# A change to a kernel

A Trainium2 kernel in raw Bass. Each change is traced through the code before it is run; then its result is given, and at the end why.

## The inputs

From the reference program:

~~~python
kernel_name = 'mk_seq_preln_d1_jaxref_r8_4cb5c0'
_drawn_inputs = setup_inputs
def setup_inputs(seed: int=0):
    np.random.seed(seed)
    _w = jnp.asarray
    def _L0_attn_setup():
        import jax, jax.numpy as jnp
        import numpy as np
        HEADS = 16
        DIM_HEAD = 64
        EPS = 1e-08
        key = jax.random.key(seed)
        ks = jax.random.split(key, 5)
        B, N, D = (2, 256, 128)
        inner = HEADS * DIM_HEAD
        return {'x': jax.random.normal(ks[0], (B, N, D), jnp.float32), 'Wq': jax.random.normal(ks[1], (D, inner), jnp.float32) * D ** (-0.5), 'Wkv': jax.random.normal(ks[2], (D, 2 * inner), jnp.float32) * D ** (-0.5), 'Wo': jax.random.normal(ks[3], (inner, D), jnp.float32) * inner ** (-0.5), 'bo': jax.random.normal(ks[4], (D,), jnp.float32) * 0.02}
    _L0_attn_in = _L0_attn_setup()
    def _L0_ffn_setup():
        import jax, jax.numpy as jnp
        import numpy as np
        E, H, I = (8, 128, 64)
        NG, TKG, TOPK = (4, 2, 4)
        SCALE = 2.5
        def _mlp(x, wg, wu, wd):
            return jax.nn.silu(x @ wg) * (x @ wu) @ wd
        key = jax.random.key(seed)
        ks = jax.random.split(key, 8)
        s = 0.02
        return {'hidden_states': jax.random.normal(ks[0], (32, 32, H), jnp.float32), 'gate_w': jax.random.normal(ks[1], (E, H), jnp.float32) * np.float32(np.sqrt(2.0 / H)), 'correction_bias': jnp.zeros((E,), jnp.float32), 'Wg': jax.random.normal(ks[2], (E, H, I), jnp.float32) * s, 'Wu': jax.random.normal(ks[3], (E, H, I), jnp.float32) * s, 'Wd': jax.random.normal(ks[4], (E, I, H), jnp.float32) * s, 'Wg_s': jax.random.normal(ks[5], (H, I), jnp.float32) * s, 'Wu_s': jax.random.normal(ks[6], (H, I), jnp.float32) * s, 'Wd_s': jax.random.normal(ks[7], (I, H), jnp.float32) * s}
    _L0_ffn_in = _L0_ffn_setup()
    _d = {'L0_attn_x': _L0_attn_in['x'], 'L0_attn_Wq': _L0_attn_in['Wq'], 'L0_attn_Wkv': _L0_attn_in['Wkv'], 'L0_attn_Wo': _L0_attn_in['Wo'], 'L0_attn_bo': _L0_attn_in['bo'], 'L0_ffn_gate_w': _L0_ffn_in['gate_w'], 'L0_ffn_correction_bias': _L0_ffn_in['correction_bias'], 'L0_ffn_Wg': _L0_ffn_in['Wg'], 'L0_ffn_Wu': _L0_ffn_in['Wu'], 'L0_ffn_Wd': _L0_ffn_in['Wd'], 'L0_ffn_Wg_s': _L0_ffn_in['Wg_s'], 'L0_ffn_Wu_s': _L0_ffn_in['Wu_s'], 'L0_ffn_Wd_s': _L0_ffn_in['Wd_s']}
    _x0 = _d['L0_attn_x']
    _d['L0_attn_x'] = jax.random.normal(jax.random.fold_in(jax.random.key(seed), 1), (4, 1024, 128), dtype=_x0.dtype)
    del _x0
    return _d
def setup_inputs(seed=0):
    import zlib
    import numpy as np
    out = dict(_drawn_inputs(seed))
    spreads = {'L0_ffn_correction_bias': (0.0, 0.8)}
    factors = {'L0_attn_bo': 2.799,
     'L0_ffn_gate_w': 8.0,
     'L0_ffn_Wg': 8.0,
     'L0_ffn_Wu': 8.0,
     'L0_ffn_Wd': 8.0,
     'L0_ffn_Wg_s': 8.0,
     'L0_ffn_Wu_s': 8.0,
     'L0_ffn_Wd_s': 8.0}
    for name, (base, spread) in spreads.items():
        noise = np.random.default_rng([zlib.crc32(name.encode()), seed]).standard_normal(out[name].shape)
        drawn = base * np.exp(spread * noise) if base else spread * noise
        out[name] = jnp.asarray(drawn.astype(out[name].dtype))
    for name, factor in factors.items():
        out[name] = (out[name] * factor).astype(out[name].dtype)
    return out
~~~

## The kernel

This version passes the check below. Parts that the changes do not touch are left out, as marked.

~~~python
from contextlib import ExitStack
import concourse.bass as bass
from concourse import mybir
from concourse.alu_op_type import AluOpType as ALU
F32 = mybir.dt.float32
F32R = mybir.dt.float32r
ACT = mybir.ActivationFunctionType
AX = mybir.AxisListType
P = 128
BANK = 512
LN_EPS = 1e-5
DEN_EPS = 1e-8
TOPK_EPS = 1e-20
ROUTED_SCALE = 2.5
# ... lines 15 to 21 stand in the diff
UNITS = (("q", 0), ("q", 1), ("project", 0), ("k", 0), ("k", 1), ("v", 0), ("v", 1), ("project", 1))
LATER_X = {0: ((1, 0, False),), 1: ((1, 1, False),), 2: ((2, 0, False), (2, 1, True)), 3: ((3, 0, False),),
           7: ((3, 1, True),)}
PARTS = (("q", 0), ("q", 1), ("k", 0), ("k", 1))
FIRST_PARTS = (("k", 0), ("k swap", 0), ("q", 1), ("q swap", 1), ("q", 0), ("q swap", 0), ("k", 1))
MASKED = -3.0e38
ROWS_AFTER = (24, 26, 31)
HIGH_T = (0, 1, 3, 4)
EXTRAS = {(19, 3): ("turn", 0), (19, 6): ("turn", 1), (20, 1): ("logits", 0), (20, 3): ("turn", 2),
          (20, 5): ("turn", 3), (20, 6): ("logits", 1), (22, 2): ("weights", 0), (24, 1): ("weights", 1),
          (26, 6): ("turn", 4), (27, 1): ("turn", 5), (27, 3): ("logits", 2), (29, 3): ("weights", 2)}
STATISTICS = {(17, 0): range(0, 3), (17, 1): range(3, 6), (17, 3): range(6, 9), (17, 4): range(9, 12),
# ... lines 34 to 42 left out
for _b, (_n, _e) in enumerate(ROUTE_FROM):
    _first = _n * len(FREE_BLOCKS) + FREE_BLOCKS.index(_e)
    for _i in range(ROUTE_PARTS):
        _n, _k = divmod(_first + _i, len(FREE_BLOCKS))
        ROUTED[_n, FREE_BLOCKS[_k]] = (_b, _i)
def at_least(eng, sem, value):
    if isinstance(value, int) and value <= 0:
        return
    eng.wait_ge(sem, value)
def build(nc, x, Wq, Wkv, Wo, bo, gate_wT, bias, Wg, Wu, Wd, Wg_s, Wu_s, Wd_s, out):
    B, N, D = x.shape
    INNER = Wq.shape[1]
    DH = 64
    HP = INNER // P
    PAIRS = B * HP
    TB = N // P
    TILES = B * TB
    TT = TB // 2
    E, _, I = Wg.shape
    EI = E * I
    KD = EI // P
    NG = 4
    GS = E // NG
    QSCALE = float(DH) ** -0.5
    HALF = N // 2
    GT = HALF // P
    assert D == P and N == 2 * BANK and STEPS == 2 * TB and EI == BANK and HP == 8
# ... lines 70 to 75 left out
    with ctx:
# ... lines 77 to 80 left out
        def sem(name):
            return ctx.enter_context(nc.semaphore(name))
        ident = sb("ident", [P, P])
        later = sb("later", [P, P])
        earlier = sb("earlier", [P, E, E])
# ... lines 86 to 112 left out
        probs = [sb(f"probs{i}", [P, N]) for i in range(P_SLOTS)]
        probsT = [sb(f"probsT{i}", [P, TB + 1, 2, P]) for i in range(2)]
# ... lines 115 to 133 left out
        sig = [b[:, i * HALF:(i + 1) * HALF] for b in (probs[5], heads) for i in range(2)]
        actT = [[b[:, i * HALF:(i + 1) * HALF] for b in (probs[3 * p], probs[3 * p + 1]) for i in range(2)]
                + [probs[2][:, p * HALF:(p + 1) * HALF]] for p in range(2)]
        expert_w = [sb("expert_w", [P, KD, HALF])[:],
                    probsT[0][:].rearrange("p j h q -> p (j h q)")[:, 0:KD * HALF].rearrange("p (c q) -> p c q", c=KD)]
# ... lines 139 to 144 left out
        tie_g, above_g = sb("tie_g", [P, TB, NG, NG]), sb("above_g", [P, TB, NG, NG])
        rank_g, keep_g = sb("rank_g", [P, TB, NG]), sb("keep_g", [P, TB, NG])
        choice = sb("choice", [P, TB, E])
        tie_e, above_e = sb("tie_e", [P, TB, E, E]), sb("above_e", [P, TB, E, E])
        rank_e = sb("rank_e", [P, TB, E])
        picked = sb("picked", [P, TB, E])
        total = sb("total", [P, TB])
        rtotal = sb("rtotal", [P, TB])
        weight = [sb(f"weight{i}", [P, E, TB]) for i in range(2)]
        s_ps = [pb(f"s_ps{i}", [P, N]) for i in range(2)]
        turned = pb("turned", [P, 2, BANK])
# ... lines 156 to 161 stand in the diff
                      ("k", 1): o_ps[:], ("v", 0): m_ps[:], ("v", 1): t_ps[0]}
        x_loaded = [sem(f"x_loaded{b}") for b in range(B)]
        first_x_loaded = sem("first_x_loaded")
        first_filled = sem("first_filled")
        first_high = sem("first_high")
        first_low = sem("first_low")
        w_loaded = sem("w_loaded")
        first_w_loaded = sem("first_w_loaded")
        consts_set = sem("consts_set")
        consts_done = sem("consts_done")
        bo_added = sem("bo_added")
# ... lines 173 to 179 left out
        filled = sem("filled")
        high_ready = sem("high_ready")
        low_ready = sem("low_ready")
        wide_ready = sem("wide_ready")
        swapped = sem("swapped")
        v_filled = sem("v_filled")
        v_taken = sem("v_taken")
        s_ready = sem("s_ready")
        row_read = sem("row_read")
        max_ready = sem("max_ready")
        exp_done = sem("exp_done")
# ... lines 191 to 198 stand in the diff
        added = sem("added")
        f_normed = sem("f_normed")
        f_T = sem("f_T")
        f_T_wide = sem("f_T_wide")
        f_T_taken = sem("f_T_taken")
        f_T_low = sem("f_T_low")
        w_wide_loaded = sem("w_wide_loaded")
        w_high_ready = sem("w_high_ready")
        w_low_ready = sem("w_low_ready")
        f_logits = sem("f_logits")
        f_scores = sem("f_scores")
# ... lines 210 to 226 left out
        block = ctx.enter_context(nc.Block())
        CONST_LOADS = 8
        FIRST_W, REST_W = 3, 3
        def half(c):
            return slice(c * HALF, (c + 1) * HALF)
        def tile_cols(t):
            return slice(t * P, (t + 1) * P)
# ... lines 234 to 241 left out
        def tile_of(block, k):
            return GROUPS[block // 2 % 4][1 - k]
        def products(g):
            short, long = GROUPS[g]
            rest = [(j, 1, False, False) for j in range(short + 1, long + 1)]
            if short == 0:
                return [(0, 0, True, True), (0, 1, True, False)] + rest[:-1] + [(long, 1, False, True)]
            return [(0, None, True, False)] + rest + [(j, None, False, j == short) for j in range(1, short + 1)]
        def middle(g):
            columns = [2 if tile is None else 1 for _, tile, _, _ in products(g)]
            return min(k for k in range(len(columns)) if 2 * sum(columns[:k]) >= sum(columns))
        @block.sync
        def _(sp):
            def load_w(first, end, done):
                cols = slice(first, end)
                sp.dma_start(wqk[:, 0, cols], Wq[:, cols]).then_inc(done, 16)
                sp.dma_start(wqk[:, 1, cols], Wkv[:, cols]).then_inc(done, 16)
                sp.dma_start(wv[:, cols], Wkv[:, INNER:2 * INNER][:, cols]).then_inc(done, 16)
# ... lines 260 to 277 left out
            def swap(into, part, rows, cols, others):
                sp.dma_start(into[rows:rows + DH, 0:cols.stop - cols.start].bitcast(F32),
                             part[others:others + DH, cols].bitcast(F32)).then_inc(swapped, 16)
# ... lines 281 to 284 left out
            for m in range(1, PAIRS):
                i = m % 2
                sp.wait_ge(low_ready, m * 4 - 2)
                for into, part in ((q_high_swap[i], q_high[i]), (q_low_swap[i], q_low[i])):
                    swap(into, part, 0, slice(0, N), DH)
                    swap(into, part, DH, slice(0, N), 0)
                sp.wait_ge(low_ready, m * 4 - 1)
                for into, part in ((k_high_swap[i], k_high[i]), (k_low_swap[i], k_low[i])):
                    swap(into, part, 0, half(0), DH)
                sp.wait_ge(low_ready, m * 4)
                for into, part in ((k_high_swap[i], k_high[i]), (k_low_swap[i], k_low[i])):
                    swap(into, part, DH, half(1), 0)
                if m in ROWS_AFTER:
                    write_rows(ROWS_AFTER.index(m))
            sp.wait_ge(filled, PAIRS * 4 - 4)
# ... lines 300 to 302 left out
            for g in range(GROUPS_F):
# ... lines 304 to 307 left out
                if g == 1:
                    sp.wait_ge(pv_done, PAIRS * 4 - 1)
                for c in range(KD):
                    at_least(sp, f_weighed, (g - 2) * KD + c + 1 if g >= 2 else 0)
# ... lines 312 to 316 left out
        def _(pool):
            nc.gpsimd.memset(ident[:], 0.0)
# ... lines 319 to 321 left out
            nc.gpsimd.affine_select(out=ident[:], in_=ident[:], compare_op=ALU.not_equal, fill=1.0,
# ... lines 323 to 335 left out
            def scale(block, k):
                s = 2 * block + k
                t, pr = tile_of(block, k), probs[s % P_SLOTS]
                pool.wait_ge(rden_ready, block + 1)
                nc.gpsimd.tensor_scalar(pr[:, 0:(t + 1) * P], pr[:, 0:(t + 1) * P],
                                        rden[:, s % STEPS:s % STEPS + 1], 1.0,
                                        ALU.mult, ALU.mult).then_inc(scaled[k], 1)
            def split(m, what, c):
                i = PARTS.index((what, c))
                high, rest = (q_high, q_low) if what == "q" else (k_high, k_low)
                pool.wait_ge(wide_ready, (m - 1) * 4 + i + 1)
                nc.gpsimd.tensor_scalar(high[m % 2][:, half(c)], wide[i % 2][:], 1.0, 1.0,
                                        ALU.mult, ALU.mult).then_inc(high_ready, 1)
                pool.wait_ge(high_ready, (m - 1) * 4 + i + 1)
                nc.gpsimd.tensor_tensor(rest[m % 2][:, half(c)], wide[i % 2][:],
                                        high[m % 2][:, half(c)].bitcast(F32), ALU.subtract).then_inc(low_ready, 1)
            def low_T(g):
                pool.wait_ge(f_T_taken, g + 1)
                nc.gpsimd.tensor_tensor(ffn_T_low[g], ffn_T[g], ffn_T_high[g].bitcast(F32),
# ... lines 355 to 361 stand in the diff
                    if n == 0 and e in (2, 4, 7):
                        add_bo((2, 4, 7).index(e) + 1)
                    if n == PAIRS - 1 and e in HIGH_T:
                        low_T(HIGH_T.index(e))
            def weigh(g, c):
                n = g * CHUNKS + c
                pool.wait_ge(f_act, n + 1)
                pool.wait_ge(expert_w_loaded[g % 2][c], (g // 2 + 1) * 2 * 16)
                if c == 0:
# ... lines 371 to 378 stand in the diff
                    if (g, c) in ((1, 1), (1, 3)):
                        low_T(4 + c // 2)
                    if (g, c) in ((3, 1), (3, 3)):
                        low_T(6 + c // 2)
        @block.scalar
        def _(sc):
            def take_xT(b, c, bank):
                sc.wait_ge(normed_T, b * 2 + c + 1)
                nc.scalar.copy(xT[:, b * N + c * HALF:b * N + (c + 1) * HALF], bank).then_inc(xT_ready, 1)
            def take_first(i):
                what, c = FIRST_PARTS[i]
                sc.wait_ge(first_filled, i + 1)
                nc.scalar.activation(first_part(True, what, c), first_bank[what, c], ACT.Copy,
                                     scale=QSCALE if what[0] == "q" else 1.0).then_inc(first_high, 1)
            def take_v(m, c, bank):
                sc.wait_ge(v_filled, m * 2 + c + 1)
                nc.scalar.copy(v[m % 2][:, c * 4:(c + 1) * 4, :],
                               bank.rearrange("p (t d) -> p t d", t=4)).then_inc(v_taken, 1)
            sc.wait_ge(var_ready, 1)
            nc.scalar.activation(std[:, 0:TB], var[:, 0:TB], ACT.Sqrt).then_inc(std_ready, 1)
            for c in range(2):
                take_xT(0, c, t_ps[c])
            for i in range(len(FIRST_PARTS)):
                if i == 4:
                    sc.wait_ge(var_ready, 2)
                    nc.scalar.activation(std[:, TB:TILES], var[:, TB:TILES], ACT.Sqrt).then_inc(std_ready, 1)
                take_first(i)
            for c in range(2):
# ... lines 407 to 425 stand in the diff
                at_least(sc, low_ready, (m - 1) * 4 + i - 1)
                nc.scalar.activation(wide[i % 2][:], m_ps[:], ACT.Copy,
                                     scale=QSCALE if what == "q" else 1.0).then_inc(wide_ready, 1)
            def take_heads(n, c):
                sc.wait_ge(pv_done, n * 4 + 2 * (c + 1))
                at_least(sc, projected, (n - 1) * 2 + c + 1)
                nc.scalar.copy(heads[:, half(c)], o_ps[:]).then_inc(o_taken, 1)
            def take_unit(n, e):
                what, c = UNITS[e]
                if what in "qk" and n + 1 < PAIRS:
                    take_wide(n + 1, what, c)
                if what == "v" and n + 1 < PAIRS:
                    take_v(n + 1, c, m_ps[:])
                if n == 0:
                    for b, c, units_bank in LATER_X.get(e, ()):
                        take_xT(b, c, m_ps[:] if units_bank else o_ps[:])
            def take_turned(g, bank):
                sc.wait_ge(f_T, g + 1)
                nc.scalar.copy(ffn_T[g], bank).then_inc(f_T_wide, 1)
            def take_high(g):
                sc.wait_ge(f_T_wide, g + 1)
                nc.scalar.copy(ffn_T_high[g], ffn_T[g]).then_inc(f_T_taken, 1)
            def take_logits(b, bank):
                sc.wait_ge(f_logits, b + 1)
                at_least(sc, f_weight, b - 1)
                into, logits = scores[b % 2][:].rearrange("p t e -> p (t e)"), bank[:, 0:TB * E]
                if b < 3:
                    nc.scalar.activation(into, logits, ACT.Exp, scale=-1.0).then_inc(f_scores, 1)
                else:
                    nc.scalar.activation(into, logits, ACT.Sigmoid).then_inc(f_scores, 1)
            def deviations(first, end, spreads):
                sc.wait_ge(var_ready, spreads)
                nc.scalar.activation(std[:, first:end], var[:, first:end], ACT.Sqrt).then_inc(std_ready, 1)
            def take_weights(b, rows):
                sc.wait_ge(f_weight_T, b + 1)
                at_least(sc, weight_rows_written, (b - 1) * 16)
                nc.scalar.copy(weight_T[b % 2][:], rows).then_inc(f_weight_T_taken, 1)
            def take_extra(n, e):
                kind, i = EXTRAS[n, e]
                if kind == "turn":
                    take_turned(i, m_ps[:])
                elif kind == "logits":
# ... lines 468 to 491 stand in the diff
                        deviations(2 * TB, 3 * TB, 4)
                    if n == PAIRS - 1 and e == 2:
                        sc.wait_ge(w_wide_loaded, 2 * 16)
                        nc.scalar.copy(w_high[:], w_wide)
                        sc.wait_ge(w_loaded, CONST_LOADS * 16)
                        nc.scalar.copy(ws_high[:, 0, :], wshared[:])
# ... lines 498 to 506 stand in the diff
                sc.wait_ge(f_gates, n + 1)
                if n in (2, 3):
                    sc.wait_ge(projected, PAIRS * 2 - 3 + n)
                at_least(sc, f_act, n - 3)
                if n >= 4:
                    sc.wait_ge(f_weighed, weighed_by(n - 4))
                nc.scalar.activation(sig[n % 4][0:rows, :], s_ps[k][0:rows, 0:HALF], ACT.Sigmoid).then_inc(f_sig, 1)
            def store(g):
                sc.wait_ge(f_result, g + 1)
                sc.dma_start(out_t[:, g * GT:(g + 1) * GT, :],
                             result[g % 2].rearrange("p (t d) -> p t d", d=D)).then_inc(stored[g % 2], 16)
            for g in range(GROUPS_F):
                for c in range(CHUNKS):
                    sigmoid(g, c)
                    if (g, c) == (0, 0):
                        take_heads(PAIRS - 1, 1)
# ... lines 523 to 526 left out
                    if (g, c) in ((1, 3), (1, 4)):
                        take_turned(3 + c, turned[:, c % 2, :])
                    if (g, c) == (2, 0):
                        take_logits(3, turned[:, 0, :])
                    if (g, c) in ((2, 2), (2, 3)):
                        take_high(4 + c)
                    if (g, c) == (5, 0):
                        take_weights(3, turned[0:E * TB, 0, 0:P])
# ... lines 535 to 538 left out
            for done in stored:
                sc.wait_ge(done, GROUPS_F // 2 * 16)
        @block.vector
        def _(dve):
# ... lines 543 to 547 left out
            def spread(first, end):
                some = slice(first, end)
# ... lines 550 to 560 left out
            def statistics(tiles):
                for t in tiles:
                    last = nc.vector.bn_stats(stats[:, t, :], stream[:, t, :])
                return last
            def normalise(b, c):
                at_least(dve, normed_T, 2 * b + c - 1)
                for t in range(4 * c, 4 * c + 4):
                    tile = b * TB + t
                    last = nc.vector.tensor_scalar(normed[:, t, :], stream[:, tile, :],
                                                   mean[:, tile:tile + 1], rstd[:, tile:tile + 1],
                                                   ALU.subtract, ALU.mult)
                last.then_inc(normed_ready, 1)
# ... lines 573 to 588 left out
            for b in range(1, B):
                dve.wait_ge(x_loaded[b], 16)
                last = statistics(range(b * TB, (b + 1) * TB))
            link(last)
# ... lines 593 to 598 left out
            def row_max(block, k):
                s = 2 * block + k
                dve.wait_ge(s_ready, s + 1)
                nc.vector.tensor_reduce(neg_max[:, s % STEPS:s % STEPS + 1], s_ps[k][:], AX.X, ALU.max, negate=True)\
                    .then_inc(row_read, 1)
            def mask(block, k):
                dve.wait_ge(row_read, 2 * block + k + 1)
                diagonal = s_ps[k][:, tile_cols(tile_of(block, k))]
                nc.vector.tensor_tensor(diagonal, diagonal, later[:], ALU.add).then_inc(max_ready, 1)
            def denominators(block):
                e = block % BLOCKS
# ... lines 610 to 612 left out
            def invert(block):
                e = block % BLOCKS
                dve.wait_ge(den_summed, block + 1)
                nc.vector.reciprocal(rden[:, 2 * e:2 * e + 2], den[:, 2 * e:2 * e + 2]).then_inc(rden_ready, 1)
            def add(n, c):
# ... lines 618 to 620 left out
                twos = slice(0, 4, 3) if c == 0 else slice(1, 3)
# ... lines 622 to 624 left out
            def normalise_ffn(tiles, ends):
                for tile in tiles:
                    last = nc.vector.tensor_scalar(ffn_in[:, tile, :], stream[:, tile, :], mean[:, tile:tile + 1],
                                                   rstd[:, tile:tile + 1], ALU.subtract, ALU.mult)
                if ends:
                    last.then_inc(f_normed, 1)
# ... lines 631 to 633 left out
            def others(values, n):
                return values.unsqueeze(2).to_broadcast([P, TB, n, n])
            def own(values, n):
                return values.unsqueeze(3).to_broadcast([P, TB, n, n])
# ... lines 638 to 679 left out
            def route_weights(b):
                nc.vector.reciprocal(rtotal[:], total[:]).then_inc(f_rtotal, 1)
                dve.wait_ge(f_rtotal, b + 1)
                at_least(dve, f_weight_T, b - 1)
                nc.vector.scalar_tensor_tensor(weight[b % 2][:].rearrange("p e t -> p t e"), picked[:], ROUTED_SCALE,
                                               rtotal[:].unsqueeze(2).to_broadcast([P, TB, E]),
                                               ALU.mult, ALU.mult).then_inc(f_weight, 1)
            route = (route_sigmoid, route_groups, route_group_ties, route_choice, route_above, route_ties,
                     route_earlier, route_ahead, route_ranks, route_total, route_weights)
            for n in range(PAIRS):
                for e in range(BLOCKS):
                    block = n * BLOCKS + e
# ... lines 692 to 703 stand in the diff
                        add(n - 1, UNITS[e][1])
                    if (n, e) in STATISTICS:
                        if e == 0:
                            dve.wait_ge(added, (n - 1) * 2)
                        stats_done = statistics(STATISTICS[n, e])
                        if (n, e) in ((17, 6), (25, 4)):
                            link(stats_done)
                    if (n, e) == (18, 0):
                        spread(0, 2 * TB)
                    if (n, e) == (25, 5):
                        spread(2 * TB, 3 * TB)
# ... lines 715 to 723 left out
                    if (n, e) in ROUTED:
                        b, i = ROUTED[n, e]
                        route[i](b)
                    if n == PAIRS - 1 and e == 3:
                        dve.wait_ge(w_high_ready, 1)
                        nc.vector.tensor_tensor(w_low[:], w_wide, w_high[:].bitcast(F32), ALU.subtract)
                        high = ws_high.bitcast(F32)
                        nc.vector.tensor_tensor(ws_low[:, 0, :], wshared[:], high[:, 0, :], ALU.subtract)
                        nc.vector.tensor_tensor(ws_low[:, 1, 0:I], wshared[:, I:2 * I], high[:, 1, 0:I], ALU.subtract)
                        nc.vector.tensor_tensor(ws_low[:, 1, I:2 * I], wshared[:, 0:I], high[:, 1, I:2 * I],
                                                ALU.subtract).then_inc(w_low_ready, 1)
# ... lines 735 to 742 stand in the diff
                rows = I if c == KD else P
                some = sig[n % 4][0:rows, :]
                dve.wait_ge(f_sig, n + 1)
                nc.vector.tensor_tensor(some, s_ps[k][0:rows, 0:HALF], some, ALU.mult).then_inc(f_silu, 1)
                dve.wait_ge(f_up, n + 1)
                dve.wait_ge(f_silu, n + 1)
                if c == KD:
                    at_least(dve, f_down, (g - 1) * GT)
                nc.vector.tensor_tensor(actT[g % 2][KD][0:I, :] if c == KD else some, s_ps[k][0:rows, HALF:2 * HALF],
                                        some, ALU.mult).then_inc(f_act, 1)
            def finish(g):
                dve.wait_ge(f_down, (g + 1) * GT)
                at_least(dve, stored[g % 2], g // 2 * 16)
# ... lines 756 to 759 left out
            for g in range(GROUPS_F):
                for c in range(CHUNKS):
# ... lines 762 to 764 left out
                    if (g, c) == (0, 0):
                        add(PAIRS - 1, 1)
                    if (g, c) == (0, 1):
                        dve.wait_ge(added, 2 * PAIRS)
# ... lines 769 to 783 left out
        def _(pe):
            pe.wait_ge(consts_done, 1)
            def transpose_x(b, c, bank):
                pe.wait_ge(normed_ready, 2 * b + c + 1)
                for j in range(4):
                    last = nc.tensor.transpose(bank[:, tile_cols(j)], normed[:, 4 * c + j, :], ident[:])
                last.then_inc(normed_T, 1)
            def fill_first(what, c):
                w, bank = wqk[:, "qk".index(what[0]), :], first_bank[what, c]
                if "swap" in what:
                    for a in range(2):
                        rows, cols = slice(a * DH, (a + 1) * DH), slice((1 - a) * DH, (2 - a) * DH)
                        last = nc.tensor.matmul(bank[rows, :], w[:, cols], xT[:, half(a if what[0] == "k" else c)],
                                                start=True, stop=True)
                else:
                    last = nc.tensor.matmul(bank, w[:, 0:P], xT[:, half(c)], start=True, stop=True)
                last.then_inc(first_filled, 1)
            def fill(m, what, c):
                w, first = wqk[:, "qk".index(what), :], m // HP * N + c * HALF
                for a in range(2):
                    rows, cols = slice(a * DH, (a + 1) * DH), slice(m % HP * P + a * DH, m % HP * P + (a + 1) * DH)
                    last = nc.tensor.matmul(m_ps[rows, :], w[:, cols], xT[:, first:first + HALF],
                                            start=True, stop=True)
                last.then_inc(filled, 1)
            def in_columns(bank, four, by):
                for j in range(4):
                    for a in range(2):
                        rows = slice(a * DH, (a + 1) * DH)
                        last = nc.tensor.matmul(bank[rows, tile_cols(j)], four[:, j * P + a * DH:j * P + (a + 1) * DH],
                                                by, start=True, stop=True)
                return last
            def fill_v_first(c, bank):
                for j in range(4):
                    last = nc.tensor.matmul(bank[:, tile_cols(j)], xT[:, tile_cols(4 * c + j)],
                                            wv[:, 0:P], start=True, stop=True)
                last.then_inc(v_filled, 1)
            def fill_v(m, c):
                first = m // HP * N + c * HALF
                in_columns(m_ps, xT[:, first:first + HALF], wv[:, tile_cols(m % HP)]).then_inc(v_filled, 1)
            def project(n, c):
                pe.wait_ge(o_taken, n * 2 + c + 1)
                in_columns(m_ps, heads[:, half(c)], wo[:, n % HP, :]).then_inc(projected, 1)
            def scores_of(block, slot):
                n, s, t, h = block // BLOCKS, 2 * block + slot, tile_of(block, slot), block % 2
                i = n % 2
                if n == 0 and block < 2:
                    pe.wait_ge(first_low, (4, 6)[slot] if block == 0 else 7)
# ... lines 831 to 836 stand in the diff
                    for c in range(2):
                        rows = slice(c * DH, (c + 1) * DH)
                        qs = (queries if c == h else q_swap)[i][rows, tile_cols(t)]
# ... lines 840 to 867 stand in the diff
                        at_least(pe, o_taken, n * 2 + g // 2)
                    if group == 0:
                        pe.wait_ge(xT_ready, 7)
                for j, tile, start, stop in every[some]:
                    if tile is None:
                        rows, places = slice(j, j + short + 2, short + 1), slice(a, b + 1, b - a)
                    elif tile == 0:
                        rows, places = slice(j, j + 1), slice(a, a + 1)
                    else:
                        rows, places = slice(short + 1 + j, short + 2 + j), slice(b, b + 1)
                    for h in range(2):
                        last = nc.tensor.matmul(
                            o_ps[h * DH:(h + 1) * DH, :].rearrange("p (t q) -> p t q", q=P)[:, places, :],
                            v[n % 2][:, j, h * DH:(h + 1) * DH], buf[:, rows, h, :], start=start, stop=stop)
                if second:
                    last.then_inc(pv_done, 1)
            def turn(g, bank):
                pe.wait_ge(f_normed, g + 1)
                for j in range(GT):
                    last = nc.tensor.transpose(bank[:, tile_cols(j)], ffn_in[:, g * GT + j, :], ident[:])
                last.then_inc(f_T, 1)
            def logits(b, bank):
                for t in range(TB):
                    last = nc.tensor.matmul(bank[:, t * E:(t + 1) * E],
                                            xT[:, (b * TB + t) * P:(b * TB + t + 1) * P], wgate[:],
                                            start=True, stop=True)
                last.then_inc(f_logits, 1)
            def turn_weights(b, rows):
                pe.wait_ge(f_weight, b + 1)
                nc.tensor.transpose(rows, weight[b % 2][:].rearrange("p e t -> p (e t)"), ident[:])\
                    .then_inc(f_weight_T, 1)
            def extra(n, e):
                if e in (0, 3):
                    pe.wait_ge(added, 2 * n - 2 + e // 3)
                elif e in (6, 7):
# ... lines 903 to 908 left out
                elif kind == "logits":
# ... lines 910 to 913 left out
            def unit(n, e):
                what, c = UNITS[e]
                fills = n + 1 < PAIRS
# ... lines 917 to 919 left out
                if (what, c) == ("q", 0) and fills:
                    if n > 1:
                        pe.wait_ge(added, 2 * n - 2)
                    elif n > 0:
# ... lines 924 to 939 left out
                if what == "project" and n > 0:
                    if fills and c == 0:
                        pe.wait_ge(wide_ready, n * 4 + 2)
                    elif fills:
# ... lines 944 to 947 left out
                if n == 0:
                    for b, c, units_bank in LATER_X.get(e, ()):
                        if units_bank and e == 2:
                            pe.wait_ge(wide_ready, 2)
                        elif units_bank:
                            pe.wait_ge(v_taken, 4)
                        else:
                            pe.wait_ge(xT_ready, 2 + e)
                        transpose_x(b, c, m_ps if units_bank else o_ps)
            for c in range(2):
                transpose_x(0, c, t_ps[c])
            pe.wait_ge(first_w_loaded, FIRST_W * 16)
            pe.wait_ge(xT_ready, 1)
            for what, c in FIRST_PARTS:
                if what == "k swap":
                    pe.wait_ge(xT_ready, 2)
                fill_first(what, c)
            for n in range(PAIRS):
# ... lines 966 to 972 stand in the diff
                    scores_of(block, 1)
                    if block == 0:
                        fill_v_first(1, first_bank["v", 1])
                        pe.wait_ge(first_low, len(FIRST_PARTS))
                        pe.wait_ge(rest_w_loaded, REST_W * 16)
# ... lines 978 to 985 stand in the diff
            def wide_products(out_, high, low, g):
                nc.tensor.matmul(out_, high, ffn_T_high[g], start=True, stop=False)
                nc.tensor.matmul(out_, low, ffn_T_high[g], start=False, stop=False)
                return nc.tensor.matmul(out_, high, ffn_T_low[g], start=False, stop=True)
            def step(g, c):
                n, k = g * CHUNKS + c, (g * CHUNKS + c) % 2
                at_least(pe, f_act, n - 1)
                if c == 0:
                    pe.wait_ge(f_T_low, g + 1)
                for o, done in ((0, f_gates), (1, f_up)):
                    if c == KD:
                        high, low = ws_high[:, o, :], ws_low[:, o, :]
                    else:
                        some = slice(o * EI + c * P, o * EI + (c + 1) * P)
                        high, low = w_high[:, some], w_low[:, some]
                    wide_products(s_ps[k][:, half(o)], high, low, g).then_inc(done, 1)
            def down(g, j):
                bank = down_ps[g % 2]
                if j == 0:
                    pe.wait_ge(f_weighed, (g + 1) * KD)
                    pe.wait_ge(f_act, (g + 1) * CHUNKS)
                    if g == 0:
                        pe.wait_ge(f_padded, 1)
                    elif g == 1:
                        pe.wait_ge(added, 2 * PAIRS)
                    at_least(pe, f_result, g - 1)
                for c in range(CHUNKS):
                    last = nc.tensor.matmul(bank[:, tile_cols(j)], actT[g % 2][c][:, tile_cols(j)], wd[:, c, :],
# ... lines 1014 to 1027 stand in the diff
            values(PAIRS * 4 - 1, False)
            values(PAIRS * 4 - 1, True)
            pe.wait_ge(exp_done, PAIRS * STEPS)
# ... lines 1031 to 1038 stand in the diff
                        step(g, c)
                    if g > 0 and c > 0:
                        down(g - 1, c - 1)
                    if (g, c) in ((1, 2), (1, 3)):
                        turn(4 + c, turned[:, (1 + c) % 2, :])
                    if (g, c) == (1, 4):
                        pe.wait_ge(f_T_wide, 8)
                        logits(3, turned[:, 0, :])
                    if (g, c) == (4, 4):
                        pe.wait_ge(f_scores, 4)
                        turn_weights(3, turned[0:E * TB, 0, 0:P])
            for j in range(GT):
# ... lines 1051 to 1072 left out
~~~

## The check

Each version is built for the chip and then run in the instruction-level simulator with its race detector on. The run must end, and the outputs must be finite and agree with the reference within bounds. A version can fail by a data race, a semaphore race, a deadlock, NaN or inf, wrong values, a read of memory that it has not written, or a refusal by the build. The simulator fills memory that was never written with NaN and refuses most reads of bytes that still belong to an earlier tile.

## Change 1, to the kernel above

~~~diff
--- before.py
+++ after.py
@@ -15,7 +15,7 @@
 TOPK, TOP_GROUPS = 4, 2
 STEPS = 16
 BLOCKS = STEPS // 2
-FIRST_T, SECOND_T = 1, 0
+LONG, SHORT = 0, 1
 P_SLOTS = 6
 GROUPS = ((0, 7), (3, 4), (1, 6), (2, 5))
 PLACES = ((0, 3), (1, 2), (0, 3), (1, 2))
@@ -156,6 +156,7 @@
         t_ps = [turned[:, i, :] for i in range(2)]
         o_ps = pb("o_ps", [P, BANK])
         m_ps = pb("m_ps", [P, BANK])
+        spill = s_ps[SHORT][:, BANK:BANK + P]
         down_ps = [o_ps, m_ps]
         first_bank = {("k", 0): s_ps[0][:, 0:BANK], ("k swap", 0): t_ps[0], ("q", 1): s_ps[0][:, BANK:2 * BANK],
                       ("q swap", 1): t_ps[1], ("q", 0): s_ps[1][:, 0:BANK], ("q swap", 0): s_ps[1][:, BANK:2 * BANK],
@@ -191,8 +192,9 @@
         den_summed = sem("den_summed")
         rden_ready = sem("rden_ready")
         scaled = [sem("scaled_long"), sem("scaled_short")]
-        t_ready = [sem("t_ready_long"), sem("t_ready_short")]
-        t_taken = [sem("t_taken_long"), sem("t_taken_short")]
+        t_ready = sem("t_ready")
+        t_taken = sem("t_taken")
+        spill_taken = sem("spill_taken")
         pv_done = sem("pv_done")
         o_taken = sem("o_taken")
         projected = sem("projected")
@@ -355,7 +357,7 @@
                                         ALU.subtract).then_inc(f_T_low, 1)
             for n in range(PAIRS):
                 for e in range(BLOCKS):
-                    for k in (FIRST_T, SECOND_T):
+                    for k in (LONG, SHORT):
                         scale(n * BLOCKS + e, k)
                     if UNITS[e][0] in "qk" and n + 1 < PAIRS:
                         split(n + 1, *UNITS[e])
@@ -371,8 +373,7 @@
                     at_least(pool, f_down, (g - 1) * GT)
                 nc.gpsimd.tensor_tensor(actT[g % 2][c], sig[n % 4], expert_w[g % 2][:, c, :],
                                         ALU.mult).then_inc(f_weighed, 1)
-            for all_turned in t_ready:
-                pool.wait_ge(all_turned, PAIRS * BLOCKS)
+            pool.wait_ge(t_ready, PAIRS * BLOCKS)
             for g in range(GROUPS_F):
                 for c in range(KD):
                     weigh(g, c)
@@ -407,19 +408,20 @@
                 take_v(0, c, first_bank["v", c])
             def exps(block, k):
                 s, t = 2 * block + k, tile_of(block, k)
-                at_least(sc, t_ready[k], block - P_SLOTS // 2 + 1)
+                at_least(sc, t_ready, block - P_SLOTS // 2 + 1)
                 sc.wait_ge(max_ready, s + 1)
                 nc.scalar.activation(probs[s % P_SLOTS][:, 0:(t + 1) * P], s_ps[k][:, 0:(t + 1) * P],
                                      ACT.Exp, bias=neg_max[:, s % STEPS:s % STEPS + 1],
                                      accum_out=exp_sum[:, s % STEPS:s % STEPS + 1]).then_inc(exp_done, 1)
-            def take_T(block, k):
-                group, t = block // 2, tile_of(block, k)
-                row = GROUPS[group % 4][0] + 1 if k == 0 else 0
+            def take_spill(block):
+                group = block // 2
                 at_least(sc, pv_done, group - 1)
-                sc.wait_ge(t_ready[k], block + 1)
+                sc.wait_ge(t_ready, block + 1)
+                nc.scalar.copy(probsT[group % 2][:, TB, block % 2, :], spill).then_inc(spill_taken, 1)
+            def take_T(block):
                 nc.scalar.copy(
-                    probsT[group % 2][:, row:row + t + 1, block % 2, :].rearrange("p j (r q) -> p r j q", r=2),
-                    turned[:, :, 0:(t + 1) * DH].rearrange("p r (j q) -> p r j q", q=DH)).then_inc(t_taken[k], 1)
+                    probsT[block // 2 % 2][:, 0:TB, block % 2, :].rearrange("p j (r q) -> p r j q", r=2),
+                    turned[:].rearrange("p r (j q) -> p r j q", q=DH)).then_inc(t_taken, 1)
             def take_wide(m, what, c):
                 i = PARTS.index((what, c))
                 sc.wait_ge(filled, (m - 1) * 4 + i + 1)
@@ -468,24 +470,27 @@
                     take_logits(i, m_ps)
                 else:
                     take_weights(i, m_ps[0:E * TB, 0:P])
+            def behind(n, e):
+                take_unit(n, e)
+                if e == 7:
+                    take_heads(n, 0)
+                elif n > 0 and e == 3:
+                    take_heads(n - 1, 1)
             for n in range(PAIRS):
                 for e in range(BLOCKS):
                     block = n * BLOCKS + e
+                    if block >= 2:
+                        take_spill(block - 2)
+                    if block >= 1:
+                        behind(*divmod(block - 1, BLOCKS))
+                    if block >= 2:
+                        take_T(block - 2)
                     if (n, e) in EXTRAS:
                         take_extra(n, e)
-                    if block >= 2:
-                        take_T(block - 2, SECOND_T)
                     exps(block, 0)
                     exps(block, 1)
-                    if block >= 1:
-                        take_T(block - 1, FIRST_T)
-                    take_unit(n, e)
                     if n == PAIRS - 1 and e in HIGH_T:
                         take_high(HIGH_T.index(e))
-                    if e == 7:
-                        take_heads(n, 0)
-                    elif n > 0 and e == 3:
-                        take_heads(n - 1, 1)
                     if (n, e) == (18, 2):
                         deviations(0, 2 * TB, 3)
                     if (n, e) == (26, 0):
@@ -498,9 +503,11 @@
                         nc.scalar.copy(ws_high[:, 1, 0:I], wshared[:, I:2 * I])
                         nc.scalar.copy(ws_high[:, 1, I:2 * I], wshared[:, 0:I]).then_inc(w_high_ready, 1)
             end = PAIRS * BLOCKS
-            take_T(end - 2, SECOND_T)
-            take_T(end - 1, FIRST_T)
-            take_T(end - 1, SECOND_T)
+            take_spill(end - 2)
+            behind(PAIRS - 1, BLOCKS - 1)
+            take_T(end - 2)
+            take_spill(end - 1)
+            take_T(end - 1)
             def sigmoid(g, c):
                 n, k = g * CHUNKS + c, (g * CHUNKS + c) % 2
                 rows = I if c == KD else P
@@ -692,12 +699,11 @@
                     if n == 0:
                         for b, c, _ in LATER_X.get(e, ()):
                             normalise(b, c)
-                    row_max(block, 0)
                     if block > 0:
                         denominators(block - 1)
+                        invert(block - 1)
+                    row_max(block, 0)
                     mask(block, 0)
-                    if block > 0:
-                        invert(block - 1)
                     row_max(block, 1)
                     mask(block, 1)
                     if UNITS[e][0] == "project" and n > 0:
@@ -735,8 +741,7 @@
             denominators(PAIRS * BLOCKS - 1)
             invert(PAIRS * BLOCKS - 1)
             add(PAIRS - 1, 0)
-            for all_turned in t_ready:
-                dve.wait_ge(all_turned, PAIRS * BLOCKS)
+            dve.wait_ge(t_ready, PAIRS * BLOCKS)
             nc.vector.memset(probs[2][I:P, :], 0.0).then_inc(f_padded, 1)
             def activate(g, c):
                 n, k = g * CHUNKS + c, (g * CHUNKS + c) % 2
@@ -831,6 +836,8 @@
                 elif block % BLOCKS == 0 and slot == 0:
                     pe.wait_ge(swapped, n * SWAP_DMAS * 16)
                 at_least(pe, exp_done, s - 1)
+                if slot == SHORT:
+                    at_least(pe, spill_taken, block - 1)
                 three = ((q_high, q_high_swap, k_high, k_high_swap), (q_low, q_low_swap, k_high, k_high_swap),
                          (q_high, q_high_swap, k_low, k_low_swap))
                 for k, (queries, q_swap, keys, k_swap) in enumerate(three):
@@ -840,28 +847,38 @@
                         ks = keys[i][rows, half(c)] if c == h else k_swap[i][rows, :]
                         last = nc.tensor.matmul(s_ps[slot][:, half(c)], qs, ks, start=(k == 0), stop=(k == 2))
                 last.then_inc(s_ready, 1)
-            def transposes(block, k):
-                slot = (2 * block + k) % P_SLOTS
-                pe.wait_ge(scaled[k], block + 1)
+            def transposes(block):
                 if block == 0:
                     pe.wait_ge(v_taken, 2)
-                if k == FIRST_T:
-                    at_least(pe, t_taken[SECOND_T], block)
-                else:
-                    pe.wait_ge(t_taken[FIRST_T], block + 1)
-                for j in range(tile_of(block, k) + 1):
+                at_least(pe, t_taken, block)
+                at_least(pe, spill_taken, block)
+                long, short = tile_of(block, LONG), tile_of(block, SHORT)
+                places = [(LONG, j, turned, (short + 1 + j) * DH) for j in range(long)]
+                places += [(SHORT, j, turned, j * DH) for j in range(short + 1)]
+                def turn_half(k, j, into, at, r):
+                    rows, cols = slice(r * DH, (r + 1) * DH), tile_cols(j)
+                    into = into[:, r, at:at + DH] if into is turned else into[:, r * DH:(r + 1) * DH]
+                    return nc.tensor.transpose(into, probs[(2 * block + k) % P_SLOTS][rows, cols], ident[rows, rows])
+                pe.wait_ge(scaled[LONG], block + 1)
+                for i, place in enumerate(places[:-2]):
+                    if i == long:
+                        pe.wait_ge(scaled[SHORT], block + 1)
                     for r in range(2):
-                        rows = slice(r * DH, (r + 1) * DH)
-                        last = nc.tensor.transpose(turned[:, r, j * DH:(j + 1) * DH],
-                                                   probs[slot][rows, tile_cols(j)], ident[rows, rows])
-                last.then_inc(t_ready[k], 1)
+                        turn_half(*place, r)
+                if long >= len(places) - 2:
+                    pe.wait_ge(scaled[SHORT], block + 1)
+                pe.wait_ge(row_read, 2 * min(block + 2, PAIRS * BLOCKS))
+                spilled = (LONG, long, spill, 0)
+                for place, r in ((places[-2], 0), (spilled, 1), (places[-1], 0), (places[-2], 1), (spilled, 0)):
+                    turn_half(*place, r)
+                turn_half(*places[-1], 1).then_inc(t_ready, 1)
             def values(group, second):
                 n, g = divmod(group, 4)
                 (short, _), (a, b) = GROUPS[g], PLACES[g]
                 every, some = products(g), (slice(middle(g), None) if second else slice(0, middle(g)))
                 buf = probsT[group % 2]
                 if not second:
-                    for taken in t_taken:
+                    for taken in (t_taken, spill_taken):
                         pe.wait_ge(taken, 2 * group + 2)
                     pe.wait_ge(v_taken, n * 2 + 2)
                     if g % 2 == 0:
@@ -966,7 +983,7 @@
                 for e in range(BLOCKS):
                     block = n * BLOCKS + e
                     if block >= 2:
-                        transposes(block - 2, FIRST_T)
+                        transposes(block - 2)
                     scores_of(block, 0)
                     if block == 0:
                         fill_v_first(0, first_bank["v", 0])
@@ -978,8 +995,6 @@
                         pe.wait_ge(v_taken, 1)
                     if (n, e) in EXTRAS:
                         extra(n, e)
-                    if block >= 2:
-                        transposes(block - 2, SECOND_T)
                     unit(n, e)
                     if block >= 4:
                         values((block - 4) // 2, block % 2 == 1)
@@ -1014,14 +1029,12 @@
                                             start=(c == 0), stop=(c == CHUNKS - 1))
                 last.then_inc(f_down, 1)
             end = PAIRS * BLOCKS
-            transposes(end - 2, FIRST_T)
+            transposes(end - 2)
             values(PAIRS * 4 - 2, False)
-            transposes(end - 2, SECOND_T)
+            values(PAIRS * 4 - 2, True)
             pe.wait_ge(added, 2 * PAIRS - 2)
             project(PAIRS - 1, 0)
-            transposes(end - 1, FIRST_T)
-            values(PAIRS * 4 - 2, True)
-            transposes(end - 1, SECOND_T)
+            transposes(end - 1)
             pe.wait_ge(exp_done, PAIRS * STEPS - 1)
             pe.wait_ge(w_low_ready, 1)
             step(0, 0)
@@ -1031,8 +1044,7 @@
             step(0, 1)
             pe.wait_ge(added, 2 * PAIRS - 1)
             project(PAIRS - 1, 1)
-            for taken in t_taken:
-                pe.wait_ge(taken, PAIRS * BLOCKS)
+            pe.wait_ge(t_taken, PAIRS * BLOCKS)
             for g in range(GROUPS_F):
                 for c in range(CHUNKS):
                     if (g, c) not in ((0, 0), (0, 1)):
~~~

### Trace

1. Hunks in diff order.
   - `FIRST_T, SECOND_T` become `LONG, SHORT = 0, 1`.
   - New `spill = s_ps[SHORT][:, BANK:BANK + P]`, the first 128 columns of bank 1 of `s_ps[1]`.
   - Paired `t_ready`/`t_taken` become single semaphores, and `spill_taken` is new.
   - Pool scales the long tile first; its tail waits on one `t_ready`.
   - ACT: `exps` uses the single `t_ready`. `take_spill` and `take_T` replace the two-part copy. `behind` delays `take_unit` and `take_heads` by one block. The tail is reordered.
   - DVE: `denominators` and `invert` move before `row_max`; its tail waits once.
   - PE: `scores_of` waits `spill_taken` for SHORT. `transposes(block)` does both tiles. `values` waits both taken semaphores. Main loop and tail are reordered.

2. Layout. `GROUPS` is (0,7), (3,4), (1,6), (2,5), so short + long = 7. SHORT j goes to slots 0..short, and LONG j < long to slots short+1..7. That is eight slots × 64 = 512 columns, exactly one bank per r. LONG j = long goes to `spill` and then to row `TB` = 8. The old row was short+1+long = 8, so it is the same. `take_T` fills rows 0..7, so every row that `products` names is written. `spill` holds r=0 in columns 0..63 and r=1 in 64..127, matching the 128 queries of row 8.

3. Waits inside `transposes`. For long=7, `places[:-2]` is six LONG entries; `i == long` never fires, but `long >= 6` waits `scaled[SHORT]` before `places[-1]`. For long=6 the same line waits. For long=5 and 4 the loop waits at i=5 and i=4. Every SHORT read is covered. Both tiles use `probs[(2 * block + k) % P_SLOTS]`, the slot `scale` used.

4. Does the spill overwrite scores still needed? At PE block b, `transposes(b-2)` waits `row_read >= 2b`, so `row_max(b-1, 1)` is done. What remains to be read of `s_ps[1]` is `mask(b-1, 1)` and `exps(b-1, 1)`, on tile t ≤ 3 and columns below 512, all in bank 0. The spill is in bank 1, so neither bytes nor bank meet. Numbers: b=2 waits 4; b=100 waits 200; `end-2` waits 512; `end-1` is clamped to 512, all rows read.

5. Do scores overwrite the spill? `scores_of(b, 1)` waits `spill_taken >= b-1`, which is `take_spill(b-2)`, the one just issued. For b=0 and 1 nothing was spilled. The next `transposes` waits `t_taken` and `spill_taken` at its own block number, so the former contents are copied. Scores restart bank 1 with `start=(k == 0)` over all 512 columns, and no group is open there when the transposes write. In the tail, `step(0, 1)` writes `s_ps[1]` after `values(127, False)`, which waited `spill_taken >= 256`, and after `exp_done` of 512.

6. Two row tiles write one bank: spill r=1 reads rows 64..127, spill r=0 rows 0..63. The Trainium skill's PSUM page says different row tiles must not write one bank at once. The order is (p[-2],0), (spill,1), (p[-1],0), (p[-2],1), (spill,0), (p[-1],1). Between the spill writes stands (p[-2],1), in the same row tile as (spill,1), so it has to follow that one through the tile. The skill's TensorE page says matmuls start and end in program order; (spill,0) starts after (p[-2],1). The other writes go to `turned` bank r from row tile r only. The neighbouring scores writes to the spill bank are kept away by `row_read` and `spill_taken`. This is closed by issue order rather than a semaphore, so some risk stays.

7. `t_ready` stands on the last transpose only. Ends are in program order, so it covers the spill transposes too.

8. ACT cycle check. At block b, `take_spill(b-2)` needs `t_ready` b-1, which needs `scaled` b-1. That needs `invert(b-2)` at DVE block b-1, which needs `exps(b-2)`, issued two ACT blocks back. `row_read` 2b needs scores of b-1, whose `exp_done` and `spill_taken` b-2 come from ACT block b-1 or earlier. No cycle.

9. Delayed `behind`. PE `unit(b)` may wait for the copy of unit b-1, now in ACT block b. That stands after `take_spill(b-2)`, whose transposes precede `unit(b)` on PE, and before `exps(b)`. It resolves. Extras: PE does extra(b) after the copy of unit b-1; ACT does `behind(b-1)`, then `take_extra`, and PE extra(b) does not need `exps(b)`. Pool issues `scale(b-2)` before the split of unit b-2, so the later `wide_ready` does not hold back the scaling the transposes need.

10. `take_heads`. For (n,0), `pv_done` 4n+2 comes from PE block 8n+7, and ACT takes it in block 8n+8. `values(4n+2, False)` at PE block 8n+8 wants `o_taken` 2n+1, after transposes(8n+6). For (n-1,1), 4n comes at PE block 8n+3, is taken at ACT 8n+4, and `values(4n, False)` at 8n+4 finds it. First trips: `xT_ready` 7 for `values` at block 4 is given by `behind(0, 3)` in ACT block 4, the counts being 2+1+1+2+1 = 7.

11. `probsT` reuse. `take_spill` waits `pv_done >= group-1`; `take_T` has no such wait but always follows `take_spill` of the same block on the ACT queue, already past that wait. Group g-2 finishes at PE block 2g+1, before the block 2g+2 where it is needed. `values(g)` at PE block 2g+4 needs taken 2g+2, from ACT block 2g+3. `exps` reuses a slot after `t_ready` b-2, i.e. transposes(b-3), the previous user.

12. DVE order. `denominators(b-1)` before `row_max(b, 0)` needs exps of b-1, which need only DVE block b-1. `invert` keeps its `den_summed` wait. No cycle and no lost wait.

13. Tail. `transposes(254)`. `values(126)` wants taken 254 (ACT block 255) and `o_taken` 63. ACT: `take_spill(254)` has `pv_done` 126 from PE block 255, then `behind(31, 7)` gives `o_taken` 63, then `take_T(254)`. `transposes(255)` wants 255 of each taken semaphore and `scaled` 256; all arrive. `take_spill(255)` and `take_T(255)` then feed `values(127)`. `step(0, 0)` uses `s_ps[0]` after `exp_done` 511, which is s=510. Pool and DVE overwrite `probs` only after `t_ready` 256.

14. Left out: several waits in `unit` and `extra`, and the aliases of `w_wide`. No printed line makes them depend on the old placement.

15. No fault is found. The riskiest new access is the spill, which both row tiles write beside live scores in `s_ps[1]`. It is closed by `pe.wait_ge(row_read, 2 * min(block + 2, PAIRS * BLOCKS))`, by the interleaved half order, and by `at_least(pe, spill_taken, block - 1)`. The forecast is a pass; a bank conflict between the two spill halves is the main alternative.

Verdict before the run: it passes the check (chance of passing: 80 in 100).

### Result

The version failed with a data race.

~~~text
PsumBankConflict: PSUM bank conflict (core 0): PE WRITE(s_ps1) and the earlier PE WRITE(s_ps1) both use PSUM bank 3, partitions 0-31, and nothing orders them: the earlier instruction is PE instruction #76 and engine PE is only synchronized with PE instructions through #56. PSUM collision: two Tensor Engine matmuls from different row tiles (stationary operands at SBUF partitions 64 and 0, tiling mode 64x128) write the same PSUM bank quadrant (partitions 0-127 and 0-127) without ordering. The PE array runs different row tiles of one tiling mode concurrently; on trn2 this is NRT error 1004 (PSUM_COLLISION) at 4 or more fp32 columns per matmul and silently wrong sums at 1-2 columns.
Prior Instruction I-9675 :  PE Matmult out=[dt.float32@s_ps1_set+576:[[1024, 128], [1, 64]]] in=[dt.float32@ident_set+8256:[[128, 64], [1, 64]], dt.float32@probs0_set+66432:[[1024, 64], [1, 128]]] start_tensor_calc=True stop_tensor_calc=True is_transpose=True tile_size=(64, 128) tile_position=(64, 0) 
Current Instruction I-9678 :  PE Matmult out=[dt.float32@s_ps1_set+512:[[1024, 128], [1, 64]]] in=[dt.float32@ident_set:[[128, 64], [1, 64]], dt.float32@probs0_set+896:[[1024, 64], [1, 128]]] start_tensor_calc=True stop_tensor_calc=True is_transpose=True tile_size=(64, 128) tile_position=(0, 0) 
~~~

## Trying a fix

The message names two PE transposes into bank 3, the upper bank of `s_ps1`. The prior one, I-9675, writes at 576 from SBUF partition 64: it is `(spilled, 1)`. The current one, I-9678, writes at 512 from partition 0: it is `(spilled, 0)`. PE is synchronized only through #56, and the prior is #76. Step 6 of the trace named this pair but took issue order and the half between them as enough; queue order does not separate row tiles. The added `for place, r in (...)` line sets it off. The repair must order the halves, use one row tile, or give each row tile its own bank. A single 128-row transpose puts both halves in the same columns and needs no semaphore. Elsewhere each bank of `turned` and of the scores keeps one row tile of this mode.

~~~diff
--- before.py
+++ after.py
@@ -869,6 +869,6 @@
                     pe.wait_ge(scaled[SHORT], block + 1)
                 pe.wait_ge(row_read, 2 * min(block + 2, PAIRS * BLOCKS))
-                spilled = (LONG, long, spill, 0)
-                for place, r in ((places[-2], 0), (spilled, 1), (places[-1], 0), (places[-2], 1), (spilled, 0)):
+                nc.tensor.transpose(spill, probs[(2 * block + LONG) % P_SLOTS][:, tile_cols(long)], ident[:])
+                for place, r in ((places[-2], 0), (places[-1], 0), (places[-2], 1)):
                     turn_half(*place, r)
                 turn_half(*places[-1], 1).then_inc(t_ready, 1)
~~~

One full-height transpose fills `spill` with queries 0 to 127 in the same columns, so no second row tile writes that bank between the waits on `row_read` and `spill_taken`. `t_ready` still follows on a later transpose. No count changes. The new risk is the switch from 128-row to 64-row tiles, but the neighbouring writes go to `turned`. The larger risk is a later deadlock or race that the early stop hid, perhaps in the left-out lines. Chance of passing: 81 in 100.

The patched version passed the check.

The run confirms that one full-height transpose in place of the two spill halves closes the reported conflict; the patched version was not run on a chip. The patch cures the fault: the spilled tile no longer comes from two row tiles, and no wait is added. It gives up the half-by-half turning of the spilled tile and its interleaving with the last halves in `turned`. The printed code shows no other place to mend.

## Why change 1 failed

The rule that decides the case is in the message and on the Trainium skill's PSUM page: TensorE writes from different row tiles of one tiling mode into one bank × quadrant need software synchronization. Before the change, the function `transposes` wrote only to `turned[:, r, ...]`, so each bank took one row tile from it.

That page measured error 1004 for such overlapping writes. Whether these two overlap on a chip, with a transpose of the first one's row tile between them, is not run and not settled.

The trace in hindsight. Step 6 had the right pair and the right rule, then dismissed them: "(spill,0) starts after (p[-2],1)" and "This is closed by issue order rather than a semaphore". It assumed that a transpose of the same row tile, issued in between, forces (spill,1) to complete first. Ordered starts and ends do not keep two writes apart, since different row tiles of one tiling mode can run together.

Step 15 repeats the error by listing "the interleaved half order" as a closure, though it names the right alternative. The recounts in steps 2, 3, 10, 11 and 13 hold.

To carry over. When a change makes PE transposes or matmuls from different row tiles of one tiling mode write the same quadrant of one PSUM bank, look for a completion increment on the first, or on a PE matmul or transpose after it, and a wait for it before the second, or for an explicit PE drain between them. One instruction that covers all the rows, or a separate bank for each row tile, removes the need. Program order, or another matmul or transpose placed between them, does not count as that ordering.
